# Causal masking of the row-maximum pass moved from TensorE to VectorE, with a bf16 mask table and a smaller DMA scratch

A Trainium2 kernel in raw Bass, reviewed for correctness before it was run.

## The reference

~~~python
import numpy as np
import jax
import jax.numpy as jnp
def _softmax(x, axis=-1):
    return jax.nn.softmax(x, axis=axis)
def _gelu(x):
    return jax.nn.gelu(x, approximate=True)
def _silu(x):
    return jax.nn.silu(x)
def _sigmoid(x):
    return jax.nn.sigmoid(x)
def _layernorm(x, axis=-1, eps=1e-05):
    m = jnp.mean(x, axis=axis, keepdims=True)
    v = jnp.var(x, axis=axis, keepdims=True)
    return (x - m) / jnp.sqrt(v + eps)
def _scatter_add(tgt, idx, src, axis=0):
    return tgt.at[idx].add(src)
def _segment_sum(src, seg, n):
    return jax.ops.segment_sum(src, seg, n)
kernel_name = 'mk_decoder_preln_d1_seqx_r4_e54141'
def setup_inputs(seed: int=0):
    np.random.seed(seed)
    _w = jnp.asarray
    def _rec_inputs():
        import jax
        import jax.numpy as jnp
        _rk = jax.random.key(seed)
        x = -0.000125 + 0.9999 * jax.random.normal(jax.random.fold_in(_rk, 1), (2, 512, 1024), jnp.float32)
        _lenS = 512 - jax.random.randint(jax.random.fold_in(_rk, 7), (2,), 0, max(1, 512 // 4) + 1, jnp.int32)
        _lenS2 = 1024 - jax.random.randint(jax.random.fold_in(_rk, 8), (2,), 0, max(1, 1024 // 4) + 1, jnp.int32)
        _ctx_4096P = jax.random.normal(jax.random.fold_in(_rk, 11), (2, 16, 1024), jnp.float32)
        _ctx_4096c = jax.random.dirichlet(jax.random.fold_in(_rk, 511), 0.3 * jnp.ones((16,), jnp.float32), (2, 1024))
        _ctx_4096t = jnp.einsum('bsk,bkd->bsd', _ctx_4096c, _ctx_4096P)
        _ctx_4096t = _ctx_4096t * jax.lax.rsqrt(jnp.mean(jnp.square(_ctx_4096t)) + 1e-12) * 0.953939
        ctx_4096 = -5.72187e-05 + 0.999849 * (_ctx_4096t + 0.3 * jax.random.normal(jax.random.fold_in(_rk, 611), (2, 1024, 1024), jnp.float32))
        return (x, ctx_4096)
    x, ctx_4096 = _rec_inputs()
    def _L0_attn_setup():
        import jax, jax.numpy as jnp
        import numpy as np
        import math
        B, T, D_IN, D_OUT = (2, 512, 1024, 1024)
        N_HEADS, N_KV = (32, 8)
        HEAD_DIM = D_OUT // N_HEADS
        GROUP_SIZE = N_HEADS // N_KV
        ROPE_BASE = 500000.0
        CTX = 512
        def _rope_tables(head_dim, base, seq_len):
            inv_freq = 1.0 / base ** (jnp.arange(0, head_dim, 2, dtype=jnp.float32) / head_dim)
            t = jnp.arange(seq_len, dtype=jnp.float32)
            freqs = jnp.einsum('i,j->ij', t, inv_freq)
            return (jnp.cos(freqs), jnp.sin(freqs))
        def _apply_rope(x, cos, sin):
            x1, x2 = jnp.split(x, 2, axis=-1)
            c = cos[None, None]
            s = sin[None, None]
            return jnp.concatenate([x1 * c - x2 * s, x1 * s + x2 * c], axis=-1)
        key = jax.random.key(seed)
        ks = jax.random.split(key, 5)
        scale = 0.02
        return {'x': jax.random.normal(ks[0], (B, T, D_IN), dtype=jnp.float32), 'Wq': jax.random.normal(ks[1], (D_IN, D_OUT), dtype=jnp.float32) * scale, 'Wk': jax.random.normal(ks[2], (D_IN, N_KV * HEAD_DIM), dtype=jnp.float32) * scale, 'Wv': jax.random.normal(ks[3], (D_IN, N_KV * HEAD_DIM), dtype=jnp.float32) * scale, 'Wo': jax.random.normal(ks[4], (D_OUT, D_OUT), dtype=jnp.float32) * scale}
    _L0_attn_all = _L0_attn_setup()
    _L0_attn_in = {k: v for k, v in _L0_attn_all.items() if k in ('Wq', 'Wk', 'Wv', 'Wo')}
    del _L0_attn_all
    def _L0_xattn_setup():
        import jax, jax.numpy as jnp
        import numpy as np
        QMIN = 0.0
        QMAX = 255.0
        def fake_quant(x, scale, zp):
            s = scale.reshape(())
            z = zp.reshape(())
            q = jnp.clip(jnp.round(x / s + z), QMIN, QMAX)
            return (q - z) * s
        key = jax.random.key(seed)
        k1, k2 = jax.random.split(key)
        B, M, K, N = (4, 512, 1024, 1024)
        x1 = jax.random.normal(k1, (B, M, K), dtype=jnp.float32)
        x2 = jax.random.normal(k2, (B, K, N), dtype=jnp.float32)
        x1_scale = jnp.full((1,), 8.0 / 255.0, dtype=jnp.float32)
        x1_zp = jnp.full((1,), 128.0, dtype=jnp.float32)
        x2_scale = jnp.full((1,), 8.0 / 255.0, dtype=jnp.float32)
        x2_zp = jnp.full((1,), 128.0, dtype=jnp.float32)
        return {'x1': x1, 'x2': x2, 'x1_scale': x1_scale, 'x1_zp': x1_zp, 'x2_scale': x2_scale, 'x2_zp': x2_zp}
    _L0_xattn_all = _L0_xattn_setup()
    _L0_xattn_in = {k: v for k, v in _L0_xattn_all.items() if k in ('x1_scale', 'x1_zp', 'x2_scale', 'x2_zp')}
    del _L0_xattn_all
    def _L0_ffn_setup():
        import jax, jax.numpy as jnp
        import numpy as np
        FRAC_BITS = 8
        SCALE = 1 << FRAC_BITS
        QMIN = -(1 << 15)
        QMAX = (1 << 15) - 1
        B, S, D_IN, D_OUT = (2, 512, 1024, 1024)
        def _quantize_q8_8(t):
            return jnp.round(jnp.clip(t * SCALE, QMIN, QMAX)).astype(jnp.int32)
        key = jax.random.key(seed)
        kx, kw, kb = jax.random.split(key, 3)
        x = jax.random.normal(kx, (B, S, D_IN), dtype=jnp.float32)
        weight = jax.random.normal(kw, (D_OUT, D_IN), dtype=jnp.float32) * 0.02
        bias = jax.random.normal(kb, (D_OUT,), dtype=jnp.float32) * 0.02
        return {'x': x, 'weight': weight, 'bias': bias}
    _L0_ffn_all = _L0_ffn_setup()
    _L0_ffn_in = {k: v for k, v in _L0_ffn_all.items() if k in ('weight', 'bias')}
    del _L0_ffn_all
    return {'x': x, 'ctx_4096': ctx_4096, 'L0_attn_Wq': _L0_attn_in['Wq'], 'L0_attn_Wk': _L0_attn_in['Wk'], 'L0_attn_Wv': _L0_attn_in['Wv'], 'L0_attn_Wo': _L0_attn_in['Wo'], 'L0_xattn_x1_scale': _L0_xattn_in['x1_scale'], 'L0_xattn_x1_zp': _L0_xattn_in['x1_zp'], 'L0_xattn_x2_scale': _L0_xattn_in['x2_scale'], 'L0_xattn_x2_zp': _L0_xattn_in['x2_zp'], 'L0_ffn_weight': _L0_ffn_in['weight'], 'L0_ffn_bias': _L0_ffn_in['bias']}
def reference(x, ctx_4096, L0_attn_Wq, L0_attn_Wk, L0_attn_Wv, L0_attn_Wo, L0_xattn_x1_scale, L0_xattn_x1_zp, L0_xattn_x2_scale, L0_xattn_x2_zp, L0_ffn_weight, L0_ffn_bias):
    import jax
    import jax.numpy as jnp
    def _L0_attn_ref(x, Wq, Wk, Wv, Wo):
        import jax, jax.numpy as jnp
        import numpy as np
        import math
        B, T, D_IN, D_OUT = (2, 512, 1024, 1024)
        N_HEADS, N_KV = (32, 8)
        HEAD_DIM = D_OUT // N_HEADS
        GROUP_SIZE = N_HEADS // N_KV
        ROPE_BASE = 500000.0
        CTX = 512
        def _rope_tables(head_dim, base, seq_len):
            inv_freq = 1.0 / base ** (jnp.arange(0, head_dim, 2, dtype=jnp.float32) / head_dim)
            t = jnp.arange(seq_len, dtype=jnp.float32)
            freqs = jnp.einsum('i,j->ij', t, inv_freq)
            return (jnp.cos(freqs), jnp.sin(freqs))
        def _apply_rope(x, cos, sin):
            x1, x2 = jnp.split(x, 2, axis=-1)
            c = cos[None, None]
            s = sin[None, None]
            return jnp.concatenate([x1 * c - x2 * s, x1 * s + x2 * c], axis=-1)
        b, t, _ = x.shape
        cos, sin = _rope_tables(HEAD_DIM, ROPE_BASE, t)
        q = (x @ Wq).reshape(b, t, N_HEADS, HEAD_DIM).transpose(0, 2, 1, 3)
        k = (x @ Wk).reshape(b, t, N_KV, HEAD_DIM).transpose(0, 2, 1, 3)
        v = (x @ Wv).reshape(b, t, N_KV, HEAD_DIM).transpose(0, 2, 1, 3)
        q = _apply_rope(q, cos, sin)
        k = _apply_rope(k, cos, sin)
        k_h = jnp.repeat(k, GROUP_SIZE, axis=1)
        v_h = jnp.repeat(v, GROUP_SIZE, axis=1)
        scores = jnp.einsum('bhqd,bhkd->bhqk', q, k_h) / math.sqrt(HEAD_DIM)
        causal = jnp.triu(jnp.ones((t, t), dtype=bool), k=1)
        scores = jnp.where(causal[None, None], jnp.finfo(scores.dtype).min, scores)
        attn = jax.nn.softmax(scores, axis=-1)
        ctx = jnp.einsum('bhqk,bhkd->bhqd', attn, v_h)
        ctx = ctx.transpose(0, 2, 1, 3).reshape(b, t, D_OUT)
        return ctx @ Wo
    def _L0_xattn_ref(x1, x2, x1_scale, x1_zp, x2_scale, x2_zp):
        import jax, jax.numpy as jnp
        import numpy as np
        QMIN = 0.0
        QMAX = 255.0
        def fake_quant(x, scale, zp):
            s = scale.reshape(())
            z = zp.reshape(())
            q = jnp.clip(jnp.round(x / s + z), QMIN, QMAX)
            return (q - z) * s
        q1 = fake_quant(x1, x1_scale, x1_zp)
        q2 = fake_quant(x2, x2_scale, x2_zp)
        return jnp.matmul(q1, q2)
    def _L0_ffn_ref(x, weight, bias):
        import jax, jax.numpy as jnp
        import numpy as np
        FRAC_BITS = 8
        SCALE = 1 << FRAC_BITS
        QMIN = -(1 << 15)
        QMAX = (1 << 15) - 1
        B, S, D_IN, D_OUT = (2, 512, 1024, 1024)
        def _quantize_q8_8(t):
            return jnp.round(jnp.clip(t * SCALE, QMIN, QMAX)).astype(jnp.int32)
        xq = _quantize_q8_8(x).astype(jnp.int64)
        wq = _quantize_q8_8(weight).astype(jnp.int64)
        acc = jnp.matmul(xq, wq.T)
        acc = jnp.clip(jnp.right_shift(acc, FRAC_BITS), QMIN, QMAX)
        bq = _quantize_q8_8(bias).astype(jnp.int64)
        out_q = jnp.clip(acc + bq, QMIN, QMAX).astype(jnp.int32)
        return out_q.astype(jnp.float32) / SCALE
    x = x + _L0_attn_ref(_layernorm(x, axis=-1), L0_attn_Wq, L0_attn_Wk, L0_attn_Wv, L0_attn_Wo)
    x = x + _L0_xattn_ref(_layernorm(x, axis=-1), ctx_4096, L0_xattn_x1_scale, L0_xattn_x1_zp, L0_xattn_x2_scale, L0_xattn_x2_zp)
    x = x + _L0_ffn_ref(_layernorm(x, axis=-1), L0_ffn_weight, L0_ffn_bias)
    return x
_drawn_inputs = setup_inputs
def setup_inputs(seed=0):
    import zlib
    import numpy as np
    out = dict(_drawn_inputs(seed))
    spreads = {}
    factors = {'L0_attn_Wq': 2.723, 'L0_attn_Wk': 2.759, 'L0_ffn_bias': 64.0}
    for name, (base, spread) in spreads.items():
        noise = np.random.default_rng([zlib.crc32(name.encode()), seed]).standard_normal(out[name].shape)
        drawn = base * np.exp(spread * noise) if base else spread * noise
        out[name] = jnp.asarray(drawn.astype(out[name].dtype))
    for name, factor in factors.items():
        out[name] = (out[name] * factor).astype(out[name].dtype)
    return out
~~~

## The kernel before

This version passed the check below.

Parts that the change does not touch are left out, as marked.

~~~python
from contextlib import ExitStack
import numpy as np
import concourse.bass as bass
import concourse.mybir as mybir
F32 = mybir.dt.float32
F16 = mybir.dt.float16
ALU = mybir.AluOpType
ACT = mybir.ActivationFunctionType
AX = mybir.AxisListType
P = 128
B, T, D = 2, 512, 1024
S2 = 1024
HEADS, KV, DH = 32, 8, 32
HG = HEADS // KV
HALF = DH // 2
KT = D // P
TT = T // P
NT = B * TT
NG = B * KV
VW = 2 * DH + 1
EPS = 1e-5
X_SCALE = 2.0 ** 6
W_SCALE = 2.0 ** 8
QK_SCALE = 2.0 ** 2
V_SCALE = 2.0 ** 4
P_LOG_SCALE = 12 * float(np.log(2.0))
M_UNIT = 2.0 ** 7
MASKED = -60000.0
EXP_SCALE = 1.0 / (QK_SCALE ** 2 * float(np.sqrt(DH)))
MAGIC = 1.5 * 2.0 ** 23
QMAX = 255.0
Q16MIN, Q16MAX, FRAC = -32768.0, 32767.0, 256.0
SEG = [0, 512, 1024, 896]
SCORES = 1280
QK_ROWS = 3 * DH
ST_ROWS = QK_ROWS + 2
def build(nc, x, ctx_in, wq, wk, wv, wo, s1, z1, s2, z2, ffn_w, ffn_b, rope_t, ident_t, half_t, out):
    x_tiles = x.rearrange("b (t p) d -> p (b t) d", p=P)
    out_tiles = out.rearrange("b (t p) d -> p (b t) d", p=P)
    ctx_tiles = ctx_in.rearrange("b (k p) n -> p (b k) n", p=P)
    ffn_tiles = ffn_w.rearrange("(n p) k -> p n k", p=P)
    w_src = [wk, wv] + [wq[:, 256 * c:256 * c + 256] for c in range(4)] + [wo[:, 256 * c:256 * c + 256] for c in range(4)]
    NCH = len(w_src)
    PERMUTED = [c == 0 or 2 <= c < 6 for c in range(NCH)]
    W_AT = np.cumsum([0] + [4 if p else 1 for p in PERMUTED]).tolist()
    with ExitStack() as es:
        def sb(name, shape, dt):
            return es.enter_context(nc.sbuf_tensor(name, shape, dt))
        def sem(name):
            return es.enter_context(nc.semaphore(name))
        xT = sb("xT", [P, 2, B * KT, T], F16)
        wkv = sb("wkv", [P, 2, 4, KT, P], F16)
        wqx = sb("wqx", [P, 2 * 8 * KT * P // 2], F32)
        wq_sb = wqx[:, :].bitcast(F16).rearrange("p (s n k c) -> p s n k c", s=2, n=8, k=KT)
        x1 = wqx[:, :].rearrange("p (t n) -> p t n", t=NT)
        wo_reg = sb("wo_reg", [P, 2 * 8 * KT * P], F16)
        wo_sb = wo_reg[:, :].rearrange("p (s n k c) -> p s n k c", s=2, n=8, k=KT)
        ffT = wo_reg[:, :].rearrange("p (s k n) -> p s k n", s=2, k=KT)
        qstack = sb("qstack", [P, HEADS, T], F16)
        kreg = sb("kreg", [P, NG * T // 2], F32)
        kstack = kreg[:, :].bitcast(F16).rearrange("p (g t) -> p g t", g=NG)
        vext = sb("vext", [P, TT, NG, VW], F16)
        rope = sb("rope", [P, 2, T], F32)
        ident = sb("ident", [P, P], F32)
        halves = sb("halves", [P, 4, P], F16)
        ident_h, ident_m, mask_s, mask_st = (halves[:, i, :] for i in range(4))
        ones_h = sb("ones_h", [P, P], F16)
        s1reg = sb("s1reg", [P, 8192], F32)
        stat = sb("stat", [P, NT, 2, 6], F32)
        mv = sb("mv", [P, NT, 2], F32)
        rt = sb("rt", [P, 6, NT], F32)
        mt = sb("mt", [P, HG, TT], F32)
        mh = sb("mh", [P, 2, HG * TT], F16)
        mrow = sb("mrow", [2 * HG * TT, P], F16)
        rcp = sb("rcp", [P, 2, TT], F32)
        qs = sb("qs", [P, 20], F32)
        ind = sb("ind", [P, 2], F16)
        peak = sb("peak", [P, 2], F32)
        flag = sb("flag", [P, 2], mybir.dt.int32)
        ra = sb("ra", [P, 2, NT], F32)
        xin = qstack[:, 0:16, :].rearrange("p h t -> p (h t)").bitcast(F32).rearrange("p (s n) -> p s n", s=4)
        wst = s1reg[:, 0:4096].rearrange("p (s n k c) -> p s n k c", s=2, n=2, k=KT)
        ebuf = s1reg[:, 0:2 * SCORES].rearrange("p (s n) -> p s n", s=2)
        ph = s1reg[:, 2560:3840].bitcast(F16).rearrange("p (s n) -> p s n", s=2)
        pl = s1reg[:, 3840:5120].bitcast(F16).rearrange("p (s n) -> p s n", s=2)
        rt1, rt2 = s1reg[:, 5120:5632], s1reg[:, 5632:6144]
        rx = s1reg[:, 6656:7168]
        xhl = s1reg[:, 6144:6656].bitcast(F16).rearrange("p (s n) -> p s n", s=2)
        xres = s1reg[:, 7168:8192].rearrange("p (s n) -> p s n", s=2)
        wkvf = wkv[:, :, :, :, :].rearrange("p s n k c -> p (s n k c)").bitcast(F32)
# ... lines 91 to 106 left out
        ps = es.enter_context(nc.psum_tensor("ps", [P, 8, 512], F32))
        st_ps = ps[:, 0:3, :].rearrange("p a n -> p (a n)")
        PV, OT, FILL, FLAG = 5, 6, 7, 0
# ... lines 110 to 112 left out
        scr = nc.dram_tensor("rope_scratch", (NG + 4, HG, 2, HALF, 2, T), F16, kind="Internal").ap()
# ... lines 114 to 161 left out
        def attention_d(body):
            for g in range(KV):
                body(KV + g, g, True, g < KV - 1, g // 2, g % 2)
        def one(i):
            return bass.ds(i, 1)
        def load_weight(eng, c):
# ... lines 168 to 181 left out
        FIRST_SCORES = {(8, 0): (0,), (8, 1): (1,), (9, 0): (2, 3), (9, 1): (4,), (10, 0): (5, 6), (10, 1): (7,)}
        LN_STEPS = [(0, 2), (2, 4), (4, 6), (6, 8), (0, 4), (4, 6), (6, 8), (0, 4), (4, 8)]
# ... lines 184 to 186 left out
        def two_banks(at):
            return ps[:, at:at + 2, :]
        def ctx_acc(t):
            return two_banks(4 if t < TT or t % 2 else 6)
        def ffn_acc(t):
            return two_banks(4 if t % 2 else 6)
        def fw_slot(i):
            return stage[:, i, :] if i < 4 else fw_tiles[:, i - 4, :] if i < 6 else extra if i == 6 else tmp[:, 0, :]
        FT_ORDER = [0, 1, 2, 3, 4, 5, 8, 6, 7, 9, 10, 11, 12, 13, 14, 15]
        def ft_units(tile):
            return 2 * FT_ORDER.index(tile) + 2
        def ft_bank(n):
            return 1 + n % 3
        def ft_dst(n, hl):
            tile, ks = FT_ORDER[n // 2], slice(4 * (n % 2), 4 * (n % 2) + 4)
            if tile < KT:
                return ffT[:, hl, ks, P * tile:P * tile + P]
            t = tile - KT
            b = t // TT
            return xT[:, hl, KT * b + ks.start:KT * b + ks.stop, P * (t % TT):P * (t % TT) + P]
        def half(h):
            return slice(512 * h, 512 * h + 512)
        def flat(ap):
            return ap.rearrange("p a n -> p (a n)")
        @block.sync
        def _(sp):
            for t in range(TT):
                sp.dma_start(xin[:, t, :], x_tiles[:, t, :]).then_inc(xin_in[t], 16)
            for c in range(2):
                load_weight(sp, c)
            sp.dma_start(rope[:, :, :], rope_t.rearrange("s p t -> p s t")).then_inc(const_in, 16)
            sp.dma_start(halves[:, :, :], half_t.rearrange("s p t -> p s t")).then_inc(const_in, 16)
            for i, v in enumerate((s1, s2, z1, z2)):
                sp.dma_start(qs[:, i:i + 1], v.rearrange("(a n) -> a n", a=1).broadcast_to([P, 1])).then_inc(par_in, 16)
            for t in range(TT):
                sp.wait_ge(xt_done, 2 * t + 2)
                sp.dma_start(xin[:, t, :], x_tiles[:, TT + t, :]).then_inc(xin_in[t], 16)
            def to_stack(n, to, slot, parts):
                def write(f):
                    sp.dma_start(scr[one(n), :, f, :, :, :].rearrange("a h i s t -> (a h) i (s t)"),
                                 xhl[64 * f:64 * f + 64, :, :]).then_inc(scr_written, 16)
                sp.wait_ge(rope_lo, n + 1)
                write(0)
                if not (isinstance(n, int) and n == 0):
                    sp.wait_ge(stack_ready, n * 48)
                write(1)
                sp.wait_ge(scr_written, n * 32 + 32)
                for part, hl in enumerate(parts):
                    sp.dma_start(to[DH * part:DH * part + DH, bass.ds(slot, HG), :],
                                 scr[one(n), :, :, :, hl, :].rearrange("a h f i t -> (a f i) h t")).then_inc(stack_ready, 16)
            def k_stack(n):
                to_stack(n, kstack, HG * n, (0, 1, 0))
            def q_stack(n, g):
                to_stack(n, qstack, g * HG, (0, 0, 1))
# ... lines 241 to 244 left out
            def maxima(G, slot):
                sp.wait_ge(mrow_ready, G + 1)
                sp.dma_start(qstack[QK_ROWS:ST_ROWS, bass.ds(slot, HG), :], mrow[:, :]).then_inc(mrow_in, 16)
            maxima(0, 0)
            q_stack(10, 6)
# ... lines 250 to 256 left out
            def body_d(G, g, tail, ahead, p, u):
                if ahead:
                    maxima(G + 1, (g + 1) * HG)
                if not (isinstance(g, int) and g == 0):
                    sp.wait_ge(wo_added, g)
                    v = 1 - u
                    sp.dma_start(xres[:, v:v + 1, :], x_tiles[:, one(p + u), 512 * v:512 * v + 512]).then_inc(xres_in[v], 16)
                for e in range(2):
                    if not (isinstance(g, int) and g == 0):
                        sp.wait_ge(ctx_done, g * 2 + (e - 1))
                    sp.dma_start(ctx_st[:, e:e + 1, :], ctx_tiles[:, one(g * 2 + e), :]).then_inc(ctx_in[e], 16)
            sp.wait_ge(scr_written, 32 * (NG + 4))
            attention_d(body_d)
# ... lines 270 to 278 left out
            for i in range(4):
                ffn_tile(i)
            sp.dma_start(bqm, ffn_b.rearrange("(a n) -> a n", a=1).broadcast_to([P, D])).then_inc(bias_in, 16)
            residual(9)
            sp.wait_ge(ot_done, NG)
# ... lines 284 to 298 left out
        def _(act):
            act.dma_start(ident[:, :], ident_t).then_inc(ident_in, 16)
            def rstd(i):
                act.wait_ge(var_ready, i + 1)
# ... lines 303 to 368 left out
            for n in range(4, 10):
# ... lines 370 to 372 left out
                next_weight(n + 2)
            def max_row(G, first=False):
                act.wait_ge(mt_done, G + 1)
                if not first:
# ... lines 377 to 395 left out
            def ot_high(G):
                act.wait_ge(ot_done, G + 1)
                nc.scalar.activation(xT[:, 0, one(G), :], ps[:, OT:OT + 1, :], ACT.Copy).then_inc(ot_hi, 1)
            rope_high(10)
            max_row(0, True)
            rope_high(11)
            act.wait_ge(w_lo, W_AT[NCH])
            def ctx(i, e, visit):
                act.wait_ge(ctx_in[e], visit)
                nc.scalar.activation(ctx_st[:, e, :], ctx_st[:, e, :], ACT.Identity, scale=qs[:, 5:6],
                                     bias=qs[:, 3:4]).then_inc(ctx_affine, 1)
            def q_copy(G):
# ... lines 408 to 410 left out
                nc.scalar.activation(qtile, ps[:, FILL, :], ACT.Copy).then_inc(q_out, 1)
            def body(G, g, tail, ahead, p=None, u=None):
                context = p is not None and not (isinstance(g, int) and g == 0)
                exp(G, 0)
# ... lines 415 to 453 left out
            def q1_total(t):
                act.wait_ge(q1_done, t + 1)
                if t:
                    act.wait_ge(q1_sum, t)
                nc.scalar.activation(junk, q1[:, t % 2, :], ACT.Copy, accum_out=ra[:, 0, t:t + 1]).then_inc(q1_sum, 1)
            def q1t_copy(t):
                act.wait_ge(q1t_done, t + 1)
# ... lines 461 to 545 left out
        def _(dve):
# ... lines 547 to 568 left out
            def rstd(i, scale):
                c = ln_cols(i)
                nc.vector.tensor_scalar(rt[:, 0, c], mv[:, c, 1], EPS, None, ALU.add).then_inc(var_ready, 1)
                dve.wait_ge(std_ready, i + 1)
                link(nc.vector.reciprocal(rt[:, 2, c], rt[:, 1, c]))
# ... lines 574 to 592 left out
                    dve.wait_ge(w_hi, W_AT[c] + n + 1)
                    nc.vector.scalar_tensor_tensor(dst, src, W_SCALE, high, ALU.mult, ALU.subtract).then_inc(w_lo, 1)
            def v_low(t):
                dve.wait_ge(v_hi, t + 1)
                nc.vector.scalar_tensor_tensor(vext[:, t % TT, KV * (t // TT):KV * (t // TT) + KV, DH:2 * DH],
                                               ps[:, 4 + t % 2, 0:256].rearrange("p (k d) -> p k d", k=KV),
                                               V_SCALE / (X_SCALE * W_SCALE), vext[:, t % TT, KV * (t // TT):KV * (t // TT) + KV, 0:DH],
                                               ALU.mult, ALU.subtract).then_inc(v_lo, 1)
            def rotate(n, tile, ready=None):
                dve.wait_ge(*(ready or (proj_done, n + 1)))
                if not (isinstance(n, int) and n == 0):
                    dve.wait_ge(rope_x, n)
                nc.vector.tensor_tensor(rt1, tile, rope[:, 0, :], ALU.mult)
                nc.vector.tensor_tensor(rt2[0:64, :], tile[64:128, :], rope[64:128, 1, :], ALU.mult)
                nc.vector.tensor_tensor(rt2[64:128, :], tile[0:64, :], rope[0:64, 1, :], ALU.mult).then_inc(rope_mul, 1)
            def scores_max(G, i):
                qt, hp = TT - 1 - i // 2, i % 2
                if not (isinstance(G, int) and G == 0) and i == 0:
                    dve.wait_ge(m_ready, G)
                for e in range(2):
                    dve.wait_ge(s_done, G * 16 + (2 * i + e + 1))
                    nc.vector.reduce_max(mt[:, 2 * hp + e, qt:qt + 1], ps[:, 3 + e, 0:P * (qt + 1)], AX.X).then_inc(s_max, 1)
            def split_max(G):
                dve.wait_ge(s_max, G * 16 + 16)
                if not (isinstance(G, int) and G == 0):
                    dve.wait_ge(mt_done, G)
                m = mt[:, :, :].rearrange("p h t -> p (h t)")
                nc.vector.tensor_scalar(mh[:, 0, :], m, 1.0 / M_UNIT, None, ALU.mult).then_inc(m_hi, 1)
                dve.wait_ge(m_hi, G + 1)
                nc.vector.scalar_tensor_tensor(mh[:, 1, :], m, 1.0 / M_UNIT, mh[:, 0, :], ALU.mult,
                                               ALU.subtract).then_inc(m_ready, 1)
            def p_low(G, j):
                dve.wait_ge(ph_done, G * 4 + (j + 1))
                if not (isinstance(G, int) and G == 0 and j < 2):
                    dve.wait_ge(pv_done, G * 4 + (j - 1))
                nc.vector.tensor_tensor(pl[:, j % 2, :], ebuf[:, j % 2, :], ph[:, j % 2, :], ALU.subtract).then_inc(pl_done[0], 1)
            def inverse_sum(G, j):
                dve.wait_ge(pvs_done, G * 4 + (j + 1))
                if not (isinstance(G, int) and G == 0 and j < 2):
                    dve.wait_ge(o_norm, G * 4 + (j - 1))
                nc.vector.reciprocal(rcp[:, j % 2, :], pvs[:, j % 2, :, 2 * DH]).then_inc(den_done, 1)
            def ot_low(G):
                dve.wait_ge(ot_hi, G + 1)
                nc.vector.tensor_tensor(xT[:, 1, one(G), :], ps[:, OT:OT + 1, :], xT[:, 0, one(G), :],
                                        ALU.subtract).then_inc(ot_lo, 1)
            def wo_add(c, slot, bank, visit):
                dve.wait_ge(wo_done, c + 1)
                dve.wait_ge(xres_in[slot], visit)
                nc.vector.scalar_tensor_tensor(x1[:, :, :].rearrange("p t (h n) -> p (t h) n", h=2)[:, one(c), :],
                                               ps[:, bank:bank + 1, :], 1.0 / (V_SCALE * W_SCALE),
                                               xres[:, slot:slot + 1, :], ALU.mult, ALU.add).then_inc(wo_added, 1)
            def rotate_b(n):
                rotate(n, ps[:, FILL - n % 2, :])
            def norms(i):
                for t in range(2 * i, 2 * i + 2):
                    dve.wait_ge(xin_in[t % TT], 16 * (t // TT + 1))
                    stats(t, xin[:, t % TT, :])
                rstd(i, X_SCALE)
            norms(0)
            norms(1)
            nc.vector.memset(ones_h[:, :], 1.0)
            xt_low(0)
            xt_low(1)
            weight_low(0)
            xt_low(2)
            xt_low(3)
            weight_low(1)
            norms(2)
            dve.wait_ge(const_in, 32)
            rotate_b(0)
            norms(3)
            rotate_b(1)
            for t in range(TT):
                v_low(t)
                xt_low(TT + t)
            for n in range(2, 4):
                weight_low(n)
                rotate_b(n)
                for t in range(2 * n, 2 * n + 2):
                    v_low(t)
            weight_low(4)
            weight_low(5)
            scalars()
            for n in range(4, 11):
                for i in FIRST_SCORES.get((n, 0), ()) + FIRST_SCORES.get((n, 1), ()):
                    scores_max(0, i)
                if n == 10:
                    split_max(0)
                rotate_b(n)
                if n + 2 < NCH:
                    weight_low(n + 2)
            rotate_b(11)
            def ctx(i, e):
                dve.wait_ge(ctx_affine, i + 1)
                nc.vector.tensor_scalar(ctx_st[:, e, :], ctx_st[:, e, :], MAGIC, MAGIC, ALU.add, ALU.max).then_inc(ctx_round, 1)
                dve.wait_ge(ctx_round, i + 1)
                nc.vector.tensor_scalar(q2[:, one(i), :], ctx_st[:, e:e + 1, :], MAGIC + QMAX, qs[:, 11:12], ALU.min,
                                        ALU.subtract).then_inc(ctx_done, 1)
            def attention(G, g, tail, ahead, context, late=lambda: None, middle=lambda: None):
                def ahead_max(*i):
                    for k in i if ahead else ():
# ... lines 694 to 728 left out
            def q1_steps(t):
                a = xn[:, t % 2, :]
                dve.wait_ge(ln_affine, t + 1)
                nc.vector.tensor_scalar(a, a, MAGIC, MAGIC, ALU.add, ALU.max).then_inc(q1_round, 1)
                dve.wait_ge(q1_round, t + 1)
                if t >= 2:
# ... lines 735 to 741 left out
            def context_add(t):
                dve.wait_ge(xa_done, t + 1)
                dve.wait_ge(xa_prepared, t + 1)
                nc.vector.scalar_tensor_tensor(x1[:, t, :], flat(ctx_acc(t)), qs[:, 14:15], x1[:, t, :],
                                               ALU.mult, ALU.add).then_inc(xa_added, 1)
            def needs_low(b):
                dve.wait_ge(gram_done, b + 1)
                nc.vector.reduce_max(peak[:, b:b + 1], ps[:, FLAG, 0:P * (b + 1)], AX.X).then_inc(peak_done, 1)
                dve.wait_ge(peak_done, b + 1)
                nc.vector.tensor_scalar(ind[:, b:b + 1], peak[:, b:b + 1], 0.0, None, ALU.is_gt).then_inc(ind_ready, 1)
            def set_flag(b):
                dve.wait_ge(ind_sum, b + 1)
                nc.vector.tensor_copy(flag[:, b:b + 1], ps[:, FLAG, 256 + b:257 + b]).then_inc(flag_ready, 1)
            def clip_round(ap, scale, clip_sem, n, round_sem):
                nc.vector.tensor_scalar(ap, ap, scale, Q16MIN, ALU.mult, ALU.max).then_inc(clip_sem, 1)
                dve.wait_ge(clip_sem, n)
                return nc.vector.tensor_scalar(ap, ap, Q16MAX, MAGIC, ALU.min, ALU.add).then_inc(round_sem, 1)
            def bias_steps():
                dve.wait_ge(bias_in, 16)
# ... lines 761 to 763 left out
            def xq_steps(t):
                dve.wait_ge(ln_affine, NT + t + 1)
                nc.vector.tensor_scalar(xn[:, t % 2, :], xn[:, t % 2, :], Q16MIN, Q16MAX, ALU.max, ALU.min).then_inc(xq_clip, 1)
                dve.wait_ge(xq_clip, t + 1)
                nc.vector.tensor_scalar(xn[:, t % 2, :], xn[:, t % 2, :], MAGIC, None, ALU.add).then_inc(xq_round, 1)
            def ft_low(n):
                dve.wait_ge(ft_hi, n + 1)
                nc.vector.scalar_tensor_tensor(ft_dst(n, 1), ps[:, ft_bank(n), :].rearrange("p (k n) -> p k n", k=4), MAGIC,
                                               ft_dst(n, 0), ALU.subtract, ALU.subtract).then_inc(ft_lo, 1)
            def layer_out(t):
# ... lines 774 to 776 left out
                link(nc.vector.scalar_tensor_tensor(a, a, MAGIC + Q16MAX, bqm, ALU.min, ALU.add))
                nc.vector.tensor_scalar(a, a, Q16MIN, Q16MAX, ALU.max, ALU.min).then_inc(out_clipped, 1)
            def layer_out_half(h):
                t = NT - 1
# ... lines 781 to 785 left out
                nc.vector.scalar_tensor_tensor(a, a, 1.0 / FRAC, x1[:, t, half(h)],
                                               ALU.mult, ALU.add).then_inc(out_dve, 1)
            def weight_round(i):
                dve.wait_ge(stage_in[i], 16)
# ... lines 790 to 883 left out
        def _(pool):
            nc.gpsimd.memset(vext[:, :, :, 2 * DH:VW], 1.0).then_inc(setup, 1)
            pool.wait_ge(setup, 1)
            nc.gpsimd.memset(kstack[QK_ROWS:ST_ROWS, :, :], -M_UNIT).then_inc(setup, 1)
            pool.wait_ge(setup, 2)
            def rotated_b(n):
                if n:
                    pool.wait_ge(rope_lo, n)
                pool.wait_ge(rope_mul, n + 1)
                nc.gpsimd.tensor_tensor(rx, rt1, rt2, ALU.add).then_inc(rope_x, 1)
                pool.wait_ge(rope_hi, n + 1)
                nc.gpsimd.tensor_tensor(xhl[:, 1, :], rx, xhl[:, 0, :], ALU.subtract).then_inc(rope_lo, 1)
            for n in range(12):
                rotated_b(n)
            def rotated(n):
                pool.wait_ge(rope_mul, n + 1)
                pool.wait_ge(scr_written, n * 32)
                nc.gpsimd.tensor_tensor(xhl[:, 0, :], rt1, rt2, ALU.add).then_inc(rope_hi, 1)
                pool.wait_ge(rope_lo, n)
                nc.gpsimd.tensor_tensor(rx, rt1, rt2, ALU.add).then_inc(rope_x, 1)
                pool.wait_ge(rope_x, n + 1)
                nc.gpsimd.tensor_tensor(xhl[:, 1, :], rx, xhl[:, 0, :], ALU.subtract).then_inc(rope_lo, 1)
            def head_out(G, j):
                pool.wait_ge(den_done, G * 4 + (j + 1))
                if not (isinstance(G, int) and G == 0 and j == 0):
                    pool.wait_ge(o_norm, G * 4 + j)
                nc.gpsimd.tensor_tensor(osum, pvs[:, j % 2, :, 0:DH], pvs[:, j % 2, :, DH:2 * DH], ALU.add).then_inc(o_sum, 1)
                pool.wait_ge(o_sum, G * 4 + (j + 1))
                if j == 0 and not (isinstance(G, int) and G == 0):
# ... lines 913 to 915 left out
            def p_low(G, j):
# ... lines 917 to 919 left out
                nc.gpsimd.tensor_tensor(pl[:, j % 2, :], ebuf[:, j % 2, :], ph[:, j % 2, :], ALU.subtract).then_inc(pl_done[1], 1)
            def body(G, g, tail, ahead, p=None, u=None):
                if tail:
                    head_out(G - 1, 3)
# ... lines 924 to 945 left out
            def residual_add(t):
                pool.wait_ge(out_scaled, t + 1)
                nc.gpsimd.tensor_tensor(ffn_out[t % 4], ffn_out[t % 4], x1[:, t, :], ALU.add).then_inc(out_pool, 1)
            def weight_round(i):
                w = fw_slot(i)
                pool.wait_ge(stage_in[i], 16)
                link(nc.gpsimd.tensor_scalar(w, w, FRAC, Q16MIN, ALU.mult, ALU.max))
                nc.gpsimd.tensor_scalar(w, w, Q16MAX, MAGIC, ALU.min, ALU.add).then_inc(fw_pool, 1)
            for t in range(NT):
                if t == 6:
# ... lines 956 to 961 left out
        def _(pe):
# ... lines 963 to 972 left out
            PAIRS = ((0, 0), (0, 1), (1, 0))
# ... lines 974 to 979 left out
            def first_k_tile():
                pe.wait_ge(w_hi, W_AT[1])
                pe.wait_ge(xt_hi, NT)
                for n, (ws, xs) in enumerate(PAIRS):
# ... lines 984 to 986 left out
                    for k in range(KT):
                        last = mm(ps[:, FILL, :], wkv[:, ws, 0, k, :], xT[:, xs, k, :], start=(k == 0 and n == 0),
                                  stop=(k == KT - 1 and n == 2))
                last.then_inc(proj_done, 1)
            def k_tile(n):
                if n >= 2:
                    pe.wait_ge(rope_mul, n - 1)
                project(ps[:, FILL - n % 2, :], lambda s, k: wkv[:, s, n % 2, k, :], n // 2).then_inc(proj_done, 1)
            def v_tile(t):
                pe.wait_ge(w_lo, W_AT[2])
                if t >= 2:
                    pe.wait_ge(v_lo, t - 1)
                for k in range(KT):
                    for n, (xs, ws) in enumerate(PAIRS):
                        last = mm(ps[:, 4 + t % 2, 0:256], xT[:, xs, KT * (t // TT) + k, P * (t % TT):P * (t % TT) + P],
                                  wkv[:, ws, 2:4, k, :], start=(k == 0 and n == 0), stop=(k == KT - 1 and n == 2))
                last.then_inc(v_done, 1)
            def scores(G, slot, i):
                qt, hp = TT - 1 - i // 2, i % 2
                if i == 0:
                    pe.wait_ge(stack_ready, G * 48 + 240)
                for e in range(2):
                    if not (isinstance(G, int) and G == 0 and i == 0):
                        pe.wait_ge(s_max, G * 16 + (2 * i + e - 1))
                    mm(ps[:, 3 + e, 0:P * (qt + 1)], qstack[0:QK_ROWS, one(slot + (2 * hp + e)), P * qt:P * qt + P],
                       kstack[0:QK_ROWS, one(G), 0:P * (qt + 1)], start=True, stop=False)
                    mm(ps[:, 3 + e, P * qt:P * (qt + 1)], ident_m, mask_s, start=False, stop=True).then_inc(s_done, 1)
            def max_transpose(G):
                pe.wait_ge(m_ready, G + 1)
                if isinstance(G, int) and G == 1:
                    pe.wait_ge(rope_mul, 12)
                if not (isinstance(G, int) and G < 2):
                    pe.wait_ge(ot_lo, G - 1)
                nc.tensor.transpose(mt_ps(G), mh[:, :, :].rearrange("p s n -> p (s n)"), ident_h).then_inc(mt_done, 1)
            def scores_t(G, slot, j):
                if j == 0:
                    pe.wait_ge(mrow_in, G * 16 + 16)
                if not (isinstance(G, int) and G == 0 and j == 0):
                    pe.wait_ge(e_done, G * 4 + j)
                for k in range(TT):
                    n = T - P * k
                    mm(st_ps[:, SEG[k]:SEG[k] + n], kstack[0:ST_ROWS, one(G), P * k:P * k + P],
                       qstack[0:ST_ROWS, one(slot + j), P * k:T], start=True, stop=False)
                    last = mm(st_ps[:, SEG[k]:SEG[k] + P], ident_m, mask_st, start=False, stop=True)
                last.then_inc(st_done, 1)
            def values(G, j):
                low, before = pl_count(G, j)
                pe.wait_ge(low, before + 1)
                if not (isinstance(G, int) and G == 0 and j == 0):
                    pe.wait_ge(pvs_done, G * 4 + j)
                for qt in range(TT):
                    for k in range(qt + 1):
                        at = SEG[k] + P * (qt - k)
                        for n, part in enumerate((ph, pl)):
                            last = mm(ps[:, PV, VW * qt:VW * qt + VW], part[:, j % 2, at:at + P],
                                      vext[:, k, one(G), :], start=(k == 0 and n == 0), stop=(k == qt and n == 1))
                last.then_inc(pv_done, 1)
            def out_transpose(G):
                pe.wait_ge(o_norm, G * 4 + 4)
                pe.wait_ge(mrow_ready, (G + 2 if not isinstance(G, int) else min(G + 2, NG)))
                for qt in range(TT):
                    last = nc.tensor.transpose(ps[:, OT, P * qt:P * qt + P], ogrp[:, qt, :], ident[:, :])
                last.then_inc(ot_done, 1)
            pe.wait_ge(ident_in, 16)
            for t in range(TT):
                xt(t)
            first_k_tile()
            k_tile(1)
            for t in range(TT):
                v_tile(t)
                xt(TT + t)
            pe.wait_ge(xt_lo, 2 * NT)
            for n in range(2, 4):
                k_tile(n)
            for t in range(TT, NT):
                v_tile(t)
            pe.wait_ge(setup, 2)
            pe.wait_ge(const_in, 32)
            pe.wait_ge(v_lo, NT)
            for n in range(4, 12):
                pe.wait_ge(w_lo, W_AT[2 + (n - 4) // 2 + 1])
                pe.wait_ge(rope_mul, n - 1)
                for half in range(2):
                    last = project(ps[:, FILL - n % 2, :], lambda s, k: wq_sb[:, s, n - 4, k, :], 0, range(4 * half, 4 * half + 4))
                    if half == 1:
                        last.then_inc(proj_done, 1)
                    for i in FIRST_SCORES.get((n, half), ()):
                        scores(0, 0, i)
                    if n == 11 and half == 0:
                        max_transpose(0)
            def attention(G, g, tail, ahead, filler):
                last_g = isinstance(g, int) and g == KV - 1
                slot, nxt = g * HG, (0 if last_g else (g + 1) * HG)
                def ahead_scores(i):
                    if ahead:
                        scores(G + 1, nxt, i)
                scores_t(G, slot, 0)
                filler(0)
                ahead_scores(0)
# ... lines 1086 to 1159 left out
            def column_sums(b):
# ... lines 1161 to 1163 left out
                else:
                    pe.wait_ge(s_max, 16 * NG)
                    pe.wait_ge(pvs_done, 4 * NG)
                for h in range(2):
# ... lines 1168 to 1200 left out
            def xqt(t):
                pe.wait_ge(xq_round, t + 1)
                ft(KT + t, xn[:, t % 2, :])
            def gram(b, low, last=False):
                for k in range(KT):
                    g = mm(ps[:, FLAG, P * b:P * b + P], low(k), low(k), start=(gram_steps[b] == 0 and k == 0),
# ... lines 1207 to 1218 left out
            def sum_flags(b):
                pe.wait_ge(ind_ready, b + 1)
                mm(ps[:, FLAG, 256 + b:257 + b], ones_h[:, :], ind[:, b:b + 1], start=True, stop=True).then_inc(ind_sum, 1)
            def product(t, k, xs, ws, halves=range(2), **kw):
                b, at = t // TT, slice(P * (t % TT), P * (t % TT) + P)
                for h in halves:
                    last = mm(ffn_acc(t)[:, h, :], xT[:, xs, KT * b + k, at], ffT[:, ws, k, 512 * h:512 * h + 512], **kw)
                return last
            def high_products(t, halves=range(2)):
                pe.wait_ge(ft_lo, ft_units(KT + t))
                if t == 0:
# ... lines 1230 to 1234 left out
                for k in range(KT - 1):
                    product(t, k, 0, 0, halves, start=(k == 0), stop=False)
            def low_products(t, low, halves=range(2)):
                if t % TT == 0:
                    pe.wait_ge(flag_ready, t // TT + 1)
                    low.append(pe.value_load(flag[0:1, t // TT:t // TT + 1]))
                with pe.If(low[-1] > 0):
                    for k in range(KT):
                        for xs, ws in ((0, 1), (1, 0), (1, 1)):
                            product(t, k, xs, ws, halves, start=False, stop=False)
                product(t, KT - 1, 0, 0, halves, start=False, stop=True).then_inc(acc_done, 1)
            def fixed_point(t, low, halves=range(2)):
                high_products(t, halves)
                low_products(t, low, halves)
            column_sums(0)
            out_transpose(NG - 1)
            for c in range(8, 16):
                pe.wait_ge(wo_added, max(c - 1, 8))
                t = P * (c // 2 - TT)
                if c == 8:
# ... lines 1255 to 1312 left out
            gram_x(7)
            high_products(TT)
            sum_flags(1)
            low_products(TT, low)
            for t in range(TT + 1, NT - 1):
                fixed_point(t, low)
            for h in range(2):
                fixed_point(NT - 1, low, (h,))
def rope_tables():
    inv = 1.0 / 500000.0 ** (np.arange(0, DH, 2, dtype=np.float32) / np.float32(DH))
    freqs = np.arange(T, dtype=np.float32)[:, None] * inv.astype(np.float32)[None, :]
    cos, sin = np.cos(freqs).T, np.sin(freqs).T
    c = np.float32(QK_SCALE / (X_SCALE * W_SCALE))
    out = np.zeros((2, 2, HG, HALF, T), np.float32)
    out[0] = cos * c
    out[1, 0] = sin * c
    out[1, 1] = -sin * c
    return out.reshape(2, P, T)
def constant_halves():
    eye = np.eye(P, dtype=np.float16)
    row, col = np.arange(P)[:, None], np.arange(P)[None, :]
    return np.stack([eye, eye * np.float16(M_UNIT), np.where(col > row, MASKED, 0.0).astype(np.float16),
                     np.where(row > col, MASKED, 0.0).astype(np.float16)])
INPUTS = ["x", "ctx_4096", "L0_attn_Wq", "L0_attn_Wk", "L0_attn_Wv", "L0_attn_Wo", "L0_xattn_x1_scale",
          "L0_xattn_x1_zp", "L0_xattn_x2_scale", "L0_xattn_x2_zp", "L0_ffn_weight", "L0_ffn_bias"]
def kernel(**inputs):
    import concourse.bacc as bacc
    from concourse.bass_utils import run_bass_kernel_spmd
    nc = bacc.Bacc("TRN2", target_bir_lowering=False, num_devices=1)
    arrays = {name: np.ascontiguousarray(inputs[name]) for name in INPUTS}
    arrays["rope"] = rope_tables()
    arrays["identity"] = np.eye(P, dtype=np.float32)
    arrays["halves"] = constant_halves()
    aps = [nc.dram_tensor("in_" + n, a.shape, mybir.dt.from_np(a.dtype), kind="ExternalInput").ap() for n, a in arrays.items()]
    out = nc.dram_tensor("out", (B, T, D), F32, kind="ExternalOutput").ap()
    build(nc, *aps, out)
    r = run_bass_kernel_spmd(nc, [{"in_" + n: a for n, a in arrays.items()}], core_ids=[0])
    return r.results[0]["out"]
~~~

## The change

The row-maximum pass no longer spends a second TensorE matmul per tile to add the causal mask to the scores. VectorE adds a bf16 mask row block and takes the maximum in one `tensor_tensor_reduce`, whose elementwise result goes to `junk` and whose accumulator goes to `mt`. One `[P, T]` table serves all four query tiles, because the slice `causal[:, T - n:T]` always ends in the triangular block. The DMA scratch is reduced to make room for the table.

~~~diff
--- before.py
+++ after.py
@@ -3,8 +3,9 @@
 import concourse.bass as bass
 import concourse.mybir as mybir
 F32 = mybir.dt.float32
 F16 = mybir.dt.float16
+BF16 = mybir.dt.bfloat16
 ALU = mybir.AluOpType
 ACT = mybir.ActivationFunctionType
 AX = mybir.AxisListType
 P = 128
@@ -25,17 +26,18 @@
 V_SCALE = 2.0 ** 4
 P_LOG_SCALE = 12 * float(np.log(2.0))
 M_UNIT = 2.0 ** 7
 MASKED = -60000.0
+LOWEST = -3.0e38
 EXP_SCALE = 1.0 / (QK_SCALE ** 2 * float(np.sqrt(DH)))
 MAGIC = 1.5 * 2.0 ** 23
 QMAX = 255.0
 Q16MIN, Q16MAX, FRAC = -32768.0, 32767.0, 256.0
 SEG = [0, 512, 1024, 896]
 SCORES = 1280
 QK_ROWS = 3 * DH
 ST_ROWS = QK_ROWS + 2
-def build(nc, x, ctx_in, wq, wk, wv, wo, s1, z1, s2, z2, ffn_w, ffn_b, rope_t, ident_t, half_t, out):
+def build(nc, x, ctx_in, wq, wk, wv, wo, s1, z1, s2, z2, ffn_w, ffn_b, rope_t, ident_t, half_t, causal_t, out):
     x_tiles = x.rearrange("b (t p) d -> p (b t) d", p=P)
     out_tiles = out.rearrange("b (t p) d -> p (b t) d", p=P)
     ctx_tiles = ctx_in.rearrange("b (k p) n -> p (b k) n", p=P)
     ffn_tiles = ffn_w.rearrange("(n p) k -> p n k", p=P)
@@ -61,10 +63,11 @@
         kstack = kreg[:, :].bitcast(F16).rearrange("p (g t) -> p g t", g=NG)
         vext = sb("vext", [P, TT, NG, VW], F16)
         rope = sb("rope", [P, 2, T], F32)
         ident = sb("ident", [P, P], F32)
-        halves = sb("halves", [P, 4, P], F16)
-        ident_h, ident_m, mask_s, mask_st = (halves[:, i, :] for i in range(4))
+        halves = sb("halves", [P, 3, P], F16)
+        ident_h, ident_m, mask_st = (halves[:, i, :] for i in range(3))
+        causal = sb("causal", [P, T], BF16)
         ones_h = sb("ones_h", [P, P], F16)
         s1reg = sb("s1reg", [P, 8192], F32)
         stat = sb("stat", [P, NT, 2, 6], F32)
         mv = sb("mv", [P, NT, 2], F32)
@@ -215,8 +218,9 @@
             for c in range(2):
                 load_weight(sp, c)
             sp.dma_start(rope[:, :, :], rope_t.rearrange("s p t -> p s t")).then_inc(const_in, 16)
             sp.dma_start(halves[:, :, :], half_t.rearrange("s p t -> p s t")).then_inc(const_in, 16)
+            sp.dma_start(causal[:, :], causal_t).then_inc(const_in, 16)
             for i, v in enumerate((s1, s2, z1, z2)):
                 sp.dma_start(qs[:, i:i + 1], v.rearrange("(a n) -> a n", a=1).broadcast_to([P, 1])).then_inc(par_in, 16)
             for t in range(TT):
                 sp.wait_ge(xt_done, 2 * t + 2)
@@ -610,9 +614,11 @@
                 if not (isinstance(G, int) and G == 0) and i == 0:
                     dve.wait_ge(m_ready, G)
                 for e in range(2):
                     dve.wait_ge(s_done, G * 16 + (2 * i + e + 1))
-                    nc.vector.reduce_max(mt[:, 2 * hp + e, qt:qt + 1], ps[:, 3 + e, 0:P * (qt + 1)], AX.X).then_inc(s_max, 1)
+                    n = P * (qt + 1)
+                    nc.vector.tensor_tensor_reduce(junk[:, 0:n], ps[:, 3 + e, 0:n], causal[:, T - n:T], 1.0, LOWEST, ALU.add,
+                                                   ALU.max, mt[:, 2 * hp + e, qt:qt + 1]).then_inc(s_max, 1)
             def split_max(G):
                 dve.wait_ge(s_max, G * 16 + 16)
                 if not (isinstance(G, int) and G == 0):
                     dve.wait_ge(mt_done, G)
@@ -657,9 +663,9 @@
             xt_low(2)
             xt_low(3)
             weight_low(1)
             norms(2)
-            dve.wait_ge(const_in, 32)
+            dve.wait_ge(const_in, 48)
             rotate_b(0)
             norms(3)
             rotate_b(1)
             for t in range(TT):
@@ -1008,10 +1014,9 @@
                 for e in range(2):
                     if not (isinstance(G, int) and G == 0 and i == 0):
                         pe.wait_ge(s_max, G * 16 + (2 * i + e - 1))
                     mm(ps[:, 3 + e, 0:P * (qt + 1)], qstack[0:QK_ROWS, one(slot + (2 * hp + e)), P * qt:P * qt + P],
-                       kstack[0:QK_ROWS, one(G), 0:P * (qt + 1)], start=True, stop=False)
-                    mm(ps[:, 3 + e, P * qt:P * (qt + 1)], ident_m, mask_s, start=False, stop=True).then_inc(s_done, 1)
+                       kstack[0:QK_ROWS, one(G), 0:P * (qt + 1)], start=True, stop=True).then_inc(s_done, 1)
             def max_transpose(G):
                 pe.wait_ge(m_ready, G + 1)
                 if isinstance(G, int) and G == 1:
                     pe.wait_ge(rope_mul, 12)
@@ -1060,9 +1065,9 @@
                 k_tile(n)
             for t in range(TT, NT):
                 v_tile(t)
             pe.wait_ge(setup, 2)
-            pe.wait_ge(const_in, 32)
+            pe.wait_ge(const_in, 48)
             pe.wait_ge(v_lo, NT)
             for n in range(4, 12):
                 pe.wait_ge(w_lo, W_AT[2 + (n - 4) // 2 + 1])
                 pe.wait_ge(rope_mul, n - 1)
@@ -1330,20 +1335,24 @@
     return out.reshape(2, P, T)
 def constant_halves():
     eye = np.eye(P, dtype=np.float16)
     row, col = np.arange(P)[:, None], np.arange(P)[None, :]
-    return np.stack([eye, eye * np.float16(M_UNIT), np.where(col > row, MASKED, 0.0).astype(np.float16),
-                     np.where(row > col, MASKED, 0.0).astype(np.float16)])
+    return np.stack([eye, eye * np.float16(M_UNIT), np.where(row > col, MASKED, 0.0).astype(np.float16)])
+def causal_rows():
+    out = np.zeros((P, T), mybir.dt.np(BF16))
+    out[:, T - P:] = np.where(np.arange(P)[None, :] > np.arange(P)[:, None], LOWEST, 0.0)
+    return out
 INPUTS = ["x", "ctx_4096", "L0_attn_Wq", "L0_attn_Wk", "L0_attn_Wv", "L0_attn_Wo", "L0_xattn_x1_scale",
           "L0_xattn_x1_zp", "L0_xattn_x2_scale", "L0_xattn_x2_zp", "L0_ffn_weight", "L0_ffn_bias"]
 def kernel(**inputs):
     import concourse.bacc as bacc
     from concourse.bass_utils import run_bass_kernel_spmd
-    nc = bacc.Bacc("TRN2", target_bir_lowering=False, num_devices=1)
+    nc = bacc.Bacc("TRN2", target_bir_lowering=False, num_devices=1, dynamic_dma_scratch_size=1024)
     arrays = {name: np.ascontiguousarray(inputs[name]) for name in INPUTS}
     arrays["rope"] = rope_tables()
     arrays["identity"] = np.eye(P, dtype=np.float32)
     arrays["halves"] = constant_halves()
+    arrays["causal"] = causal_rows()
     aps = [nc.dram_tensor("in_" + n, a.shape, mybir.dt.from_np(a.dtype), kind="ExternalInput").ap() for n, a in arrays.items()]
     out = nc.dram_tensor("out", (B, T, D), F32, kind="ExternalOutput").ap()
     build(nc, *aps, out)
     r = run_bass_kernel_spmd(nc, [{"in_" + n: a for n, a in arrays.items()}], core_ids=[0])
~~~

## The check

The check is the build for the chip, then a run in the instruction-level simulator with its race detector on. The run must end, and the outputs must be finite and agree with the reference within bounds. The ways it can end:

A. it passes
B. a data race: two accesses to the same memory (SBUF, PSUM or DRAM) that nothing orders, a PSUM bank conflict among them
C. a semaphore race: a wait that different increments can meet, or an increment or clear that is not ordered with a wait and can change what the wait sees
D. deadlock or hang: instructions wait on each other for ever, whether the build finds the cycle, the simulator stops, or the run times out
E. NaN or inf turns up in an output or on the way
F. wrong values: finite, but they differ from the reference by more than the check allows
G. a read of memory that was never written or still holds another tile's data, or an access out of bounds
H. the build refuses the kernel: no space, an operand or instruction that the hardware rules do not allow, or a check of the builder such as low-precision accumulation
I. the chip stops the program with an error

## The review, before the run

**`junk`: the riskiest buffer.** The old `reduce_max` wrote only `mt[:, 2 * hp + e, qt:qt + 1]`, a different column on each of the 16 steps. The new instruction also writes `junk[:, 0:n]` on every step, always from column 0.

Number the steps k = 2i + e.
- DVE step k+1 waits `s_done >= 16G + k + 2`.
- The PE matmul behind that increment waited `s_max >= 16G + k`, so DVE steps 0 to k-1 have completed.
- Nothing makes step k+1 wait for step k, which needs `s_max >= 16G + k + 1`.

Steps k and k+1 therefore both write `junk`, overlapping in at least 128 columns, with no semaphore between them. Steps k and k+2 are ordered through PE.

The passing code treats same-engine reuse as needing a wait.
- `q1_total` waits its own `q1_sum >= t` before ScalarE overwrites the same `junk`. The `ra` columns differ, so that wait serves only this write-after-write.
- `scores_max` waits DVE's own `m_ready` before overwriting `mt`.
- Pool waits its own `rope_lo` before reusing `rx`.

The Trainium skill's "VectorE: DVE Perf Modes" also says that the drain between Vector instructions is not a data-visibility fence. Its measurement concerns read-after-write, so it supports the concern without settling it. If the detector counts same-engine write-after-write, it fires on the first pair, `scores_max(0, 0)` with e = 0 then e = 1.

**Location and dtype of `junk`.** Its definition is in lines not shown. The visible use is `q1_total`, after attention, while the new use begins at n = 8 of the projections. If it is a view of a region live during attention, that is another race. If it is fp16, the masked -3e38 becomes -inf on the write. fp32 or bf16 holds it.

**Semaphore counts.**
- `const_in` now has three DMAs, 48 in all. Both visible waits moved from 32 to 48, and each full total is unambiguous. DVE waits before `rotate_b(0)`, long before it reads `causal`.
- `s_done` still rises once per step, now on the only matmul. `s_max` still rises 16 per group, so the waits in `split_max`, `scores` and the tail hold.

**PSUM banks 3 and 4.** PE writes `ps[:, 3 + e, 0:n]` with `start=True, stop=True` over exactly the columns that DVE reads. PE refills a bank only after `s_max` shows that the reduction two steps earlier finished. Safe.

**Operands.** One input is in PSUM and one in SBUF, within the one-PSUM-input limit in the skill's "PSUM — Partial Sum Buffer". Both inputs start at partition 0. Widths match: `T - n:T` has n columns. The remaining build risk is the argument order and legality of `tensor_tensor_reduce` with fp32 and bf16 inputs.

**Mask and layout.** For qt = 0, n = 128 and the slice is the triangular block. For qt = 3, n = 512 gives 384 zero columns and then the triangle. `col > row` matches the removed `mask_s`. `ident_m` and `mask_st` are indices 1 and 2 of the new three-entry stack. `causal` is added last to `arrays`, matching `causal_t` before `out`.

**Numerics.** -3e38 is representable in bf16, and adding scores of a few thousand in fp32 cannot overflow. The diagonal is unmasked, so each row has a real maximum and `mt` matches the old value.

**Space.** `causal` adds 1024 bytes per partition and `halves` loses 256. The visible tensors total about 212.8 kB of the roughly 208 KiB normally usable. The scratch cut gives slack, and no DMA from Pool is visible.

**Least trust:** the `junk[:, 0:n]` output in `scores_max`, one buffer for back-to-back DVE writes without a wait on `s_max`.

A 30%, B 47%, C 1%, D 1%, E 5%, F 4%, G 2%, H 9%, I 1%.

Forecast: B.

## The result

The version failed with a data race.

~~~text
RaceCondition: Single-core race (core 0)
WRITE(wkv) without proper synchronization with prior op WRITE(wkv) which is DVE instruction #138, but this WRITE is only synchronized with DVE instructions through #132.
Prior Instruction I-1713 : DVE TENSOR_TENSOR_REDUCE_ADD_MAX wait:S[s_done]>=1 out=[dt.float16@wkv_set+4096:[[8192, 128], [1, 512]], dt.float32@mt_set+3:[[16, 128], [1, 1]]] in=[dt.float32@ps_set+1536:[[4096, 128], [1, 512]], dt.bfloat16@causal_set:[[512, 128], [1, 512]], -300000000000000000000000000000000000000, 1] isa_opcode=174 verify=True op_name=TENSOR_TENSOR_REDUCE_ADD_MAX rd1_en=True subdim=0 shape=CustomDveShape.TTSS imm2=0.0 row=1 perf_max=0 stateful=False 
Current Instruction I-1715 : DVE TENSOR_TENSOR_REDUCE_ADD_MAX wait:S[s_done]>=2 out=[dt.float16@wkv_set+4096:[[8192, 128], [1, 512]], dt.float32@mt_set+7:[[16, 128], [1, 1]]] in=[dt.float32@ps_set+2048:[[4096, 128], [1, 512]], dt.bfloat16@causal_set:[[512, 128], [1, 512]], -300000000000000000000000000000000000000, 1] isa_opcode=174 verify=True op_name=TENSOR_TENSOR_REDUCE_ADD_MAX rd1_en=True subdim=0 shape=CustomDveShape.TTSS imm2=0.0 row=1 perf_max=0 stateful=False 
~~~

## The repair

A later version passed the same check. Against the failing version:

~~~diff
--- before.py
+++ after.py
@@ -610,19 +610,19 @@
                 nc.vector.tensor_tensor(rt2[0:64, :], tile[64:128, :], rope[64:128, 1, :], ALU.mult)
                 nc.vector.tensor_tensor(rt2[64:128, :], tile[0:64, :], rope[0:64, 1, :], ALU.mult).then_inc(rope_mul, 1)
             def scores_max(G, i):
                 qt, hp = TT - 1 - i // 2, i % 2
                 if not (isinstance(G, int) and G == 0) and i == 0:
                     dve.wait_ge(m_ready, G)
                 for e in range(2):
                     dve.wait_ge(s_done, G * 16 + (2 * i + e + 1))
                     n = P * (qt + 1)
-                    nc.vector.tensor_tensor_reduce(junk[:, 0:n], ps[:, 3 + e, 0:n], causal[:, T - n:T], 1.0, LOWEST, ALU.add,
+                    nc.vector.tensor_tensor_reduce(ps[:, 3 + e, 0:n], ps[:, 3 + e, 0:n], causal[:, T - n:T], 1.0, LOWEST, ALU.add,
                                                    ALU.max, mt[:, 2 * hp + e, qt:qt + 1]).then_inc(s_max, 1)
             def split_max(G):
                 dve.wait_ge(s_max, G * 16 + 16)
                 if not (isinstance(G, int) and G == 0):
                     dve.wait_ge(mt_done, G)
                 m = mt[:, :, :].rearrange("p h t -> p (h t)")
                 nc.vector.tensor_scalar(mh[:, 0, :], m, 1.0 / M_UNIT, None, ALU.mult).then_inc(m_hi, 1)
                 dve.wait_ge(m_hi, G + 1)
                 nc.vector.scalar_tensor_tensor(mh[:, 1, :], m, 1.0 / M_UNIT, mh[:, 0, :], ALU.mult,
~~~

## Why

**The fault.** In `scores_max`, every step writes its elementwise result to the same place:

`nc.vector.tensor_tensor_reduce(junk[:, 0:n], ps[:, 3 + e, 0:n], causal[:, T - n:T], 1.0, LOWEST, ALU.add,`

The replaced `reduce_max` wrote only a separate `mt` column per step, so neighbouring steps had nothing to order. The new full-width output always starts at column 0 of `junk`.

**Which instructions.** The message can be matched to the loop. The prior instruction waits `S[s_done]>=1`, reads `ps_set+1536` (bank 3) and writes `mt_set+3`, which is `mt[:, 0, 3]`. That is `scores_max(0, 0)` with e = 0. The current one waits `S[s_done]>=2`, reads `ps_set+2048` (bank 4) and writes `mt_set+7`, which is `mt[:, 1, 3]`. That is e = 1. Both write 512 fp16 columns at `wkv_set+4096`, so `junk` is an fp16 view inside `wkv`.

**Why nothing orders them.** Number the steps k = 2i + e. DVE step k waits `s_done >= 16G + k + 1`. The matmul behind that count waited `s_max >= 16G + k - 1`, except the first two of group 0 (i = 0, both e), which wait on no `s_max`. Step k therefore knows steps 0 to k-2 of its group, but not step k-1. For the pair above, k = 1 in group 0, so its matmul has no `s_max` wait at all.

**The number 132.** The tool says the write is "only synchronized with DVE instructions through #132", while the prior one is #138. At n = 8 the PE waits `rope_mul >= 7`, met by the last instruction of `rotate_b(6)`. After it DVE issues `weight_low(8)`, three instructions of `rotate_b(7)` and `weight_low(9)`. If each of those `weight_low` calls is one instruction, as `W_AT` suggests for unpermuted chunks, `scores_max(0, 0)` begins six places later. That agrees with 132 and 138, but part of `weight_low` is not printed.

**The repair.** One argument changes: `junk[:, 0:n]` becomes `ps[:, 3 + e, 0:n]`. The output now lands in place, in the bank that the step has just read.
- Steps k and k+1 write different banks, 3 and 4, so the reported pair no longer overlaps.
- Steps k and k+2 share a bank. Matmul k+2 waits `s_max >= 16G + k + 1`, which covers step k, and DVE step k+2 waits for that matmul.
- Across groups, matmul 0 of group G+1 waits `s_max >= 16G + 15`, which covers step 14, the last user of bank 3.
- The next matmul in the bank has `start=True` and writes every column that its DVE step reads, so no masked score left there is added to or read.

This is a cure. The shared destination is gone, and the existing `s_done`/`s_max` handshake orders the new one. The mask table, the three-entry `halves`, the `const_in` waits of 48, the removed mask matmul and the DMA scratch size stay as they were, so none of them caused this failure.

A `dve.wait_ge(s_max, G * 16 + (2 * i + e))` before each step would order the writes to `junk` too (not run). It would make every step wait for the one before.

**Not settled.** The run stopped at its first message. Casting scores near -3e38 to fp16 in `junk` would overflow, and whether the check would have objected is not shown. Nor is it shown whether those bytes of `wkv` hold anything else during attention. The repair removes both questions by writing fp32 to PSUM.

## On a chip

For the reported pair probably only the checker objects: both writes put discarded values in `junk`, the maxima go to different `mt` columns, and no printed line reads `junk` under that name. This rests on the code. The skill's "VectorE: DVE Perf Modes" measures stale data for a same-engine read after a write with no semaphore, not for two writes, and no chip run is shown.

## The review in hindsight

The review was right, in letter and in place. The step that decided it was counting what a DVE step learns through `s_done`: steps 0 to k-1 are known to step k+1, and step k is not. It then asked what neighbouring steps both write, and named the exact first pair, `scores_max(0, 0)` with e = 0 then e = 1.

The strongest support was the comparison with `q1_total`, where ScalarE waits on its own `q1_sum` before overwriting `junk`. That showed the passing kernel already paying for same-engine write-after-write on this buffer. The review left open whether the detector counts such pairs; the message shows that it does.

Its side remark was conditional, that an fp16 `junk` would overflow on the masked scores; the condition held, since the message prints `dt.float16@wkv_set+4096`. Whether that would have failed the check is not shown.

## What to carry to other kernels

When one instruction is swapped for a fused one, list all its outputs: a discarded elementwise result is still a write, and its buffer needs the same ordering as a useful one. With two units in flight through a handshake, count which earlier steps each wait proves complete; the step just before is often not among them. A scratch output shared by consecutive instructions of one engine other than TensorE, with no wait or explicit drain between them, is a race to this detector even though the engine's queue is in order. A destination that alternates with the handshake, such as the bank being read, can take its order from waits already there; count that they cover its last use.
